# A change to a kernel

A Trainium2 kernel in raw Bass. Each change is traced through the code before it is run; then its result is given, and at the end why.

## The inputs

From the reference program:

~~~python
kernel_name = 'mk_adaln_ffn_d1_seqx_r8_d6c93b'
~~~

The reference program's inputs, by name, type and shape:

~~~text
x: float32 [8, 128, 128]
itok_B_0_8: int32 [8]
L0_cond_W1: float32 [10, 128, 32]
L0_cond_b1: float32 [10, 32]
L0_cond_W2: float32 [10, 32, 128]
L0_cond_b2: float32 [10, 128]
L0_cond_gamma: float32 [10, 128]
L0_cond_beta: float32 [10, 128]
L0_ffn_router_w: float32 [8, 128]
L0_ffn_expert_gate: float32 [8, 128, 256]
L0_ffn_expert_up: float32 [8, 128, 256]
L0_ffn_expert_down: float32 [8, 256, 128]
L0_ffn_shared_gate: float32 [128, 256]
L0_ffn_shared_up: float32 [128, 256]
L0_ffn_shared_down: float32 [256, 128]
~~~

## The kernel

This version passes the check below. Lines that stand in the diff are not repeated here, as marked.

~~~python
from contextlib import ExitStack
import concourse.bass as bass
from concourse import mybir
from concourse.alu_op_type import AluOpType as ALU
P = 128
F32 = mybir.dt.float32
BF16 = mybir.dt.bfloat16
I32 = mybir.dt.int32
U32 = mybir.dt.uint32
ACT = mybir.ActivationFunctionType
AX_X = mybir.AxisListType.X
LN_EPS = 1e-5
def adaln_moe_kernel(nc, x, ids, w1, b1, w2, b2, gamma, beta, router_w,
                     expert_gate, expert_up, expert_down, shared_gate, shared_up, shared_down, out):
    B, S, H = x.shape
    L, _, A = w1.shape
    E, _, FF = expert_gate.shape
    K2 = FF // P
    T = B * S
    assert S == P and H == P and K2 == 2
    GROUPS = 2
    GB = B // GROUPS
    OVER = (T - P) // P
    TILES = E + OVER
    ROW = H + 1
    NO_TOKEN = 4 * T
    slots_x = nc.dram_tensor("slots_x", (TILES * P, ROW), F32, kind="Internal").ap()
    slots_r = nc.dram_tensor("slots_r", (TILES * P, H), F32, kind="Internal").ap()
    out_rows = out.rearrange("b s h -> (b s) h")
    with ExitStack() as ctx:
        def sb(name, shape, dt=F32):
            return ctx.enter_context(nc.sbuf_tensor(name, shape, dt))
        def sem(name):
            return ctx.enter_context(nc.semaphore(name))
        bank = [ctx.enter_context(nc.psum_tensor(f"bank{i}", [P, 512], F32)) for i in range(8)]
        ident = sb("ident", [P, P])
        tri = sb("tri", [P, P], BF16)
        ones = sb("ones", [P, P], BF16)
        rev = sb("rev", [P, E])
        before = sb("before", [E, E], BF16)
# ... lines 41 to 47 stand in the diff
        ids_sb = sb("ids_sb", [L, B], I32)
        w1_all = sb("w1_all", [P, L, A])
        w2_all = sb("w2_all", [A + 1, L, H])
        b1_rows = sb("b1_rows", [L, A])
        gamma_rows = sb("gamma_rows", [L, H])
        beta_rows = sb("beta_rows", [L, H])
        rw_rows = sb("rw_rows", [E, H])
        gu_sh = sb("gu_sh", [P, 2, FF])
        down_sh = sb("down_sh", [P, K2, H])
        gu_ex = sb("gu_ex", [P, E, 2 * FF])
        down_ex = sb("down_ex", [P, E, K2, H])
        lang_hot = sb("lang_hot", [L, B])
        params = sb("params", [P, 3 * B + E])
# ... lines 61 to 67 stand in the diff
        eps = sb("eps", [P, 1])
        rstd = sb("rstd", [P, B])
        z = sb("z", [P, B, H])
        nT = sb("nT", [P, B, S])
        top = sb("top", [P, B])
        score = sb("score", [P, B])
        is_top = sb("is_top", [P, B, E])
        ranked = sb("ranked", [P, B, E])
        first = sb("first", [P, B])
        hot = sb("hot", [P, B, E], BF16)
        over_k = sb("over_k", [E, OVER])
        over_n = sb("over_n", [E, 1], BF16)
        base = sb("base", [P, B])
        place_hot = sb("place_hot", [P, B, E])
        place = sb("place", [P, B])
        slot_fix = sb("slot_fix", [P, B])
        shift_hot = sb("shift_hot", [P, B, E])
        shift = sb("shift", [P, B])
        shifted = sb("shifted", [P, B])
        slot = sb("slot", [P, B], U32)
        past = sb("past", [1, OVER, E - 1])
        over_ex_f = sb("over_ex_f", [1, OVER])
        over_ex = sb("over_ex", [1, OVER], I32)
        x_rows = sb("x_rows", [P, B, ROW])
        sg = sb("sg", [P, 2, 512])
        hs = sb("hs", [P, K2, T])
        r_rows = sb("r_rows", [P, B, H])
        slot_x = sb("slot_x", [P, TILES, ROW])
# ... lines 96 to 113 stand in the diff
        slot_done, over_ex_done = sem("slot_done"), sem("over_ex_done")
        n_ps, x_rows_done = sem("n_ps"), sem("x_rows_done")
        fill_x, fill_r, x_out, r_out = sem("fill_x"), sem("fill_r"), sem("x_out"), sem("r_out")
        sg_ps, su_ps, sg_done, hs_done = sem("sg_ps"), sem("su_ps"), sem("sg_done"), sem("hs_done")
        sd_ps, r_done = sem("sd_ps"), sem("r_done")
        X_PIECES = [(0, 1), (1, 4), (4, 9), (9, TILES)]
        R_PIECES = [(0, 4), (4, TILES)]
        slot_x_in = [sem(f"slot_x_in{i}") for i in range(len(X_PIECES))]
        slot_r_in = [sem(f"slot_r_in{i}") for i in range(len(R_PIECES))]
        exT_ps, exT_done, gu_ps, eg_done = sem("exT_ps"), sem("exT_done"), sem("gu_ps"), sem("eg_done")
        eh_done, ehT_ps, ehT_done = sem("eh_done"), sem("ehT_ps"), sem("ehT_done")
        y_ps, y_done = sem("y_ps"), sem("y_done")
        y_out = [sem(f"y_out{i}") for i in range(4)]
        def piece_of(pieces, j):
# ... lines 128 to 133 stand in the diff
                regs = [engine.alloc_register(f"{row.name}_{k}") for k in range(i, min(i + 4, n))]
                engine.reg_load(regs, row[0:1, i:i + len(regs)])
                values += [engine.snap(r, min_val=0, max_val=high) for r in regs]
            return values
        block = ctx.enter_context(nc.Block())
        @block.sync
# ... lines 140 to 148 stand in the diff
            sp.dma_start(rw_rows[:], router_w).then_inc(par_in, 16)
            sp.wait_ge(dve_const, 2)
            sp.dma_start(slots_x.rearrange("(j p) w -> p j w", p=P),
                         empty_row[:].unsqueeze(1).to_broadcast([P, TILES, ROW])).then_inc(fill_x, 16)
            sp.dma_start(gu_sh[:, 0, :], shared_gate).then_inc(sh_in, 16)
            sp.dma_start(gu_sh[:, 1, :], shared_up).then_inc(sh_in, 16)
            sp.dma_start(down_sh[:], shared_down.rearrange("(k p) h -> p k h", p=P)).then_inc(sh_in, 16)
            sp.dma_start(slots_r.rearrange("(j p) h -> p j h", p=P),
                         empty_row[:, 0:H].unsqueeze(1).to_broadcast([P, TILES, H])).then_inc(fill_r, 16)
            sp.dma_start(gu_ex[:, :, 0:FF], expert_gate.rearrange("e d f -> d e f")).then_inc(gu_in, 16)
            sp.dma_start(gu_ex[:, :, FF:2 * FF], expert_up.rearrange("e d f -> d e f")).then_inc(gu_in, 16)
            sp.dma_start(down_ex[:], expert_down.rearrange("e (k p) h -> p e k h", p=P)).then_inc(down_in, 16)
            sp.wait_ge(x_out, 16 * B)
            for i, (a, b) in enumerate(X_PIECES):
                sp.dma_start(slot_x[:, a:b, :], slots_x[a * P:b * P, :].rearrange("(j p) w -> p j w", p=P)
                             ).then_inc(slot_x_in[i], 16)
            sp.wait_ge(r_out, 16 * B)
            for i, (a, b) in enumerate(R_PIECES):
                sp.dma_start(slot_r[:, a:b, :], slots_r[a * P:b * P, :].rearrange("(j p) h -> p j h", p=P)
                             ).then_inc(slot_r_in[i], 16)
        @block.gpsimd
        def _(pool):
            nc.gpsimd.memset(ident[:], 0.0).then_inc(pool_const, 1)
            pool.wait_ge(pool_const, 1)
            nc.gpsimd.affine_select(out=ident[:], in_=ident[:], compare_op=ALU.not_equal, fill=1.0, base=0,
                                    pattern=[[-1, P]], channel_multiplier=1).then_inc(pool_const, 1)
            nc.gpsimd.iota(lang_no[:], [[0, 1]], base=0, channel_multiplier=1,
                           allow_small_or_imprecise_dtypes=True).then_inc(pool_const, 1)
# ... lines 177 to 184 stand in the diff
            nc.gpsimd.affine_select(out=tri[:], in_=tri[:], compare_op=ALU.is_gt, fill=0.0, base=0,
                                    pattern=[[1, P]], channel_multiplier=-1).then_inc(pool_const, 1)
            nc.gpsimd.affine_select(out=before[:], in_=before[:], compare_op=ALU.is_gt, fill=0.0, base=0,
                                    pattern=[[1, E]], channel_multiplier=-1).then_inc(pool_const, 1)
            nc.gpsimd.iota(rev[:], [[-1, E]], base=E, channel_multiplier=0,
                           allow_small_or_imprecise_dtypes=True).then_inc(pool_const, 1)
            nc.gpsimd.iota(behind[:], [[-P, E]], base=P * (E - 1), channel_multiplier=0,
                           allow_small_or_imprecise_dtypes=True).then_inc(pool_const, 1)
            nc.gpsimd.iota(thresholds[:], [[P, OVER]], base=P, channel_multiplier=0,
                           allow_small_or_imprecise_dtypes=True).then_inc(pool_const, 1)
            nc.gpsimd.iota(bounds[:], [[P, OVER], [-P, E - 1]], base=P * (E - 2), channel_multiplier=0,
                           allow_small_or_imprecise_dtypes=True).then_inc(pool_const, 1)
            nc.gpsimd.iota(x_rows[:, :, H].bitcast(I32), [[P, B]], base=0, channel_multiplier=1).then_inc(pool_const, 1)
            pool.wait_ge(pool_const, 12)
            pool.wait_ge(fill_x, 16)
            pool.wait_ge(slot_done, 1)
            for b in range(B):
                pool.wait_ge(x_rows_done, b + 1)
                nc.gpsimd.indirect_dma_start(
                    out=slots_x, out_offset=bass.IndirectOffsetOnAxis(ap=slot[:, b:b + 1], axis=0),
                    in_=x_rows[:, b, :], in_offset=None).then_inc(x_out, 16)
            pool.wait_ge(fill_r, 16)
            for b in range(B):
                pool.wait_ge(r_done, b // GB + 1)
                nc.gpsimd.indirect_dma_start(
                    out=slots_r, out_offset=bass.IndirectOffsetOnAxis(ap=slot[:, b:b + 1], axis=0),
                    in_=r_rows[:, b, :], in_offset=None).then_inc(r_out, 16)
            for j in range(TILES):
                pool.wait_ge(slot_x_in[piece_of(X_PIECES, j)], 16)
                pool.wait_ge(y_done, j + 1)
                nc.gpsimd.indirect_dma_start(
                    out=out_rows,
                    out_offset=bass.IndirectOffsetOnAxis(ap=slot_x[:, j, H:H + 1].bitcast(U32), axis=0),
                    in_=y[:, j % 4, :], in_offset=None, bounds_check=T - 1, oob_is_err=False,
                ).then_inc(y_out[j % 4], 16)
            for i in range(4):
                pool.wait_ge(y_out[i], 16 * len(range(i, TILES, 4)))
        @block.tensor
# ... lines 223 to 275 stand in the diff
                last.then_inc(n_ps, 1)
            pe.wait_ge(pool_const, 12)
            pe.wait_ge(dve_const, 3)
            pe.wait_ge(hot_done, 1)
            for b in range(B):
                last = nc.tensor.matmul(bank[7][0:E, 0:1], hot[:, b, :], ones[:, 0:1], start=(b == 0), stop=(b == B - 1))
            last.then_inc(count_ps, 1)
            nc.tensor.matmul(bank[2][:, 0:B * E], tri[:], hot[:], start=True, stop=False, skip_group_check=True)
            for b in range(B - 1):
                last = nc.tensor.matmul(bank[2][:, (b + 1) * E:B * E], ones[:],
                                        hot[:, b:b + 1, :].to_broadcast([P, B - 1 - b, E]),
                                        start=False, stop=(b == B - 2), skip_group_check=True)
            last.then_inc(pos_ps, 1)
            nc.tensor.matmul(bank[5][:, 0:E], ones[0:1, :], behind[:], start=True, stop=False)
            pe.wait_ge(over_n_done, 1)
            nc.tensor.matmul(bank[5][:, 0:E], over_n[:].to_broadcast([E, P]), before[:],
                             start=False, stop=True).then_inc(shift_ps, 1)
            pe.wait_ge(sh_in, 48)
            for s in range(GROUPS):
                for k in range(K2):
                    i = s * K2 + k
                    if i >= 2:
                        pe.wait_ge(hs_done, i - 1)
                    for u in range(2):
                        nc.tensor.matmul(bank[SH_BANKS[k][u]][:], gu_sh[:, u, k * P:(k + 1) * P],
                                         nT[:, s * GB:(s + 1) * GB, :], start=True, stop=True
                                         ).then_inc(su_ps if u else sg_ps, 1)
            for g in range(GROUPS):
                pe.wait_ge(hs_done, K2 * (g + 1))
                pe.wait_ge(x_rows_done, GB * (g + 1))
                for b in range(g * GB, (g + 1) * GB):
                    for k in range(K2):
                        last = nc.tensor.matmul(bank[3 + 3 * g][:, (b % GB) * H:(b % GB + 1) * H],
                                                hs[:, k, b * S:(b + 1) * S], down_sh[:, k, :],
                                                start=(k == 0), stop=(k == K2 - 1))
                last.then_inc(sd_ps, 1)
            def turn_x(j):
                pe.wait_ge(slot_x_in[piece_of(X_PIECES, j)], 16)
# ... lines 314 to 344 stand in the diff
            pe.wait_ge(hs_done, K2 * GROUPS)
            pe.wait_ge(r_done, GROUPS)
            for j in range(TILES + 2):
# ... lines 348 to 364 stand in the diff
                act.wait_ge(xT_ps, g + 1)
# ... lines 366 to 384 stand in the diff
            for b in range(B):
                act.wait_ge(n_ps, b // GB + 1)
                nc.scalar.activation(x_rows[:, b, 0:H], bank[3 + 3 * (b // GB)][:, (b % GB) * H:(b % GB + 1) * H], ACT.Copy,
                                     scale=score[:, b:b + 1]).then_inc(x_rows_done, 1)
            for i in range(GROUPS * K2):
                act.wait_ge(sg_ps, i + 1)
                if i >= 2:
                    act.wait_ge(hs_done, i - 1)
                nc.scalar.activation(sg[:, i % 2, :], bank[SH_BANKS[i % K2][0]][:], ACT.Silu).then_inc(sg_done, 1)
            def x_evacuate(j):
                act.wait_ge(exT_ps, j + 1)
                if j >= 2:
                    act.wait_ge(gu_ps, j - 1)
# ... lines 398 to 409 stand in the diff
            nc.vector.memset(eps[:], LN_EPS).then_inc(warm_set, 1)
            nc.vector.memset(hT[A:A + 1, :, :], 1.0).then_inc(dve_const, 1)
            nc.vector.memset(empty_row[:, 0:H], 0.0)
            nc.vector.memset(empty_row[:, H:ROW].bitcast(I32), NO_TOKEN).then_inc(dve_const, 1)
            nc.vector.memset(ones[:], 1.0).then_inc(dve_const, 1)
# ... lines 415 to 432 stand in the diff
            def normalize(g):
                dve.wait_ge(std_done, g + 1)
# ... lines 435 to 448 stand in the diff
            nc.vector.tensor_reduce(top[:], logits, AX_X, ALU.max).then_inc(top_done, 1)
            dve.wait_ge(top_done, 1)
            nc.vector.tensor_tensor(is_top[:], logits, top[:].unsqueeze(2).to_broadcast([P, B, E]),
                                    ALU.is_equal).then_inc(route, 1)
            dve.wait_ge(route, 1)
            nc.vector.tensor_tensor(ranked[:], is_top[:], rev[:].unsqueeze(1).to_broadcast([P, B, E]),
                                    ALU.mult).then_inc(route, 1)
            dve.wait_ge(route, 2)
            nc.vector.tensor_reduce(first[:], ranked[:], AX_X, ALU.max).then_inc(route, 1)
            dve.wait_ge(route, 3)
            nc.vector.tensor_tensor(hot[:], ranked[:], first[:].unsqueeze(2).to_broadcast([P, B, E]),
                                    ALU.is_equal).then_inc(hot_done, 1)
            nc.vector.tensor_scalar(base[:], first[:], -float(P), float(P * E), ALU.mult, ALU.add).then_inc(route, 1)
            dve.wait_ge(count_ps, 1)
            nc.vector.tensor_scalar(over_k[:], thresholds[:], bank[7][0:E, 0:1], None, ALU.is_lt, ALU.add,
                                    accum_out=over_n[:]).then_inc(over_n_done, 1)
            dve.wait_ge(pos_ps, 1)
            dve.wait_ge(hot_done, 1)
            before_me = bank[2][:, 0:B * E].rearrange("p (b e) -> p b e", b=B)
            nc.vector.tensor_tensor(place_hot[:], before_me, hot[:], ALU.mult).then_inc(pos_read, 1)
            dve.wait_ge(pos_read, 1)
            nc.vector.tensor_reduce(place[:], place_hot[:], AX_X, ALU.add).then_inc(route, 1)
            dve.wait_ge(shift_ps, 1)
            nc.vector.tensor_tensor(shift_hot[:], hot[:], bank[5][:, 0:E].unsqueeze(1).to_broadcast([P, B, E]),
                                    ALU.mult).then_inc(route, 1)
            dve.wait_ge(route, 5)
            nc.vector.tensor_tensor(slot_fix[:], place[:], base[:], ALU.add).then_inc(route, 1)
            dve.wait_ge(route, 6)
            nc.vector.tensor_reduce(shift[:], shift_hot[:], AX_X, ALU.add).then_inc(route, 1)
            dve.wait_ge(route, 8)
            nc.vector.scalar_tensor_tensor(out=shifted[:], in0=place[:], scalar=float(P), in1=shift[:],
                                           op0=ALU.is_ge, op1=ALU.mult).then_inc(route, 1)
            dve.wait_ge(route, 9)
            nc.vector.tensor_tensor(slot[:], slot_fix[:], shifted[:], ALU.add).then_inc(slot_done, 1)
            nc.vector.tensor_tensor(past[:], bank[5][0:1, 1:E].unsqueeze(1).to_broadcast([1, OVER, E - 1]), bounds[:],
                                    ALU.is_le).then_inc(route, 1)
            dve.wait_ge(route, 10)
            nc.vector.tensor_reduce(over_ex_f[:], past[:], AX_X, ALU.add).then_inc(route, 1)
            dve.wait_ge(route, 11)
            nc.vector.tensor_copy(over_ex[:], over_ex_f[:]).then_inc(over_ex_done, 1)
            for i in range(GROUPS * K2):
                s, k = i // K2, i % K2
                dve.wait_ge(sg_done, i + 1)
                dve.wait_ge(su_ps, i + 1)
                nc.vector.tensor_tensor(hs[:, k, s * 512:(s + 1) * 512], sg[:, i % 2, :], bank[SH_BANKS[k][1]][:],
                                        ALU.mult).then_inc(hs_done, 1)
            for g in range(GROUPS):
                dve.wait_ge(sd_ps, g + 1)
                nc.vector.tensor_tensor(r_rows[:, g * GB:(g + 1) * GB, :], bank[3 + 3 * g][:],
# ... lines 498 to 506 stand in the diff
                dve.wait_ge(slot_r_in[piece_of(R_PIECES, j)], 16)
                if j >= 4:
                    dve.wait_ge(y_out[j % 4], 16 * (j // 4))
# ... lines 510 to 525 stand in the diff
        "L0_ffn_shared_gate", "L0_ffn_shared_up", "L0_ffn_shared_down"]
def kernel(**inputs):
    import numpy as _np
    import concourse.bacc as _bacc
    from concourse import mybir as _mybir
    from concourse.bass_utils import run_bass_kernel_spmd as _run
    nc = _bacc.Bacc("TRN2", target_bir_lowering=False, num_devices=1)
    arrays, args = {}, []
    for name in _INS:
        a = _np.ascontiguousarray(inputs[name])
        arrays[f"in_{name}_dram"] = a
        args.append(nc.dram_tensor(f"in_{name}_dram", a.shape, _mybir.dt.from_np(a.dtype), kind="ExternalInput").ap())
    out = nc.dram_tensor("out_dram", inputs["x"].shape, _mybir.dt.float32, kind="ExternalOutput").ap()
    adaln_moe_kernel(nc, *args, out)
    r = _run(nc, [arrays], core_ids=[0])
    return r.results[0]["out_dram"]
~~~

## The check

Each version is built for the chip and then run in the instruction-level simulator with its race detector on. The run must end, and the outputs must be finite and agree with the reference within bounds. A version can fail by a data race, a semaphore race, a deadlock, NaN or inf, wrong values, a read of memory that it has not written, or a refusal by the build. The simulator fills memory that was never written with NaN and refuses most reads of bytes that still belong to an earlier tile.

## Change 1, to the kernel above

~~~diff
--- before.py
+++ after.py
@@ -41,7 +41,7 @@
         behind = sb("behind", [1, E], BF16)
         thresholds = sb("thresholds", [E, OVER])
         bounds = sb("bounds", [1, OVER, E - 1])
-        warm = sb("warm", [P, 512], BF16)
+        warm = sb("warm", [P, P], BF16)
         lang_no = sb("lang_no", [P, 1])
         empty_row = sb("empty_row", [P, ROW])
         x_tok = sb("x_tok", [P, B, H])
@@ -61,7 +61,6 @@
         w1_sel = sb("w1_sel", [P, B, A])
         xT = sb("xT", [P, B, S])
         hT = sb("hT", [A + 1, B, S])
-        v = sb("v", [P, B, H])
         stats = sb("stats", [P, B, 6])
         mv = sb("mv", [P, B, 2])
         std = sb("std", [P, B])
@@ -96,18 +95,19 @@
         slot_r = sb("slot_r", [P, TILES, H])
         exT = sb("exT", [P, 2, P])
         eg = sb("eg", [P, 2, FF])
-        eh = sb("eh", [P, 2, FF])
+        eh = sb("eh", [P, 3, FF])
         ehT = sb("ehT", [P, 2, K2, P])
         y = sb("y", [P, 4, H])
-        x_in = [sem(f"x_in{i}") for i in range(3)]
+        x_in = [sem(f"x_in{i}") for i in range(2)]
         ids_in, w1_in, w2_in, par_in = sem("ids_in"), sem("w1_in"), sem("w2_in"), sem("par_in")
         sh_in, gu_in, down_in = sem("sh_in"), sem("gu_in"), sem("down_in")
         pool_const, dve_const = sem("pool_const"), sem("dve_const")
         lang_hot_done, params_ps, params_done = sem("lang_hot_done"), sem("params_ps"), sem("params_done")
-        w1_sel_done, xT_ps, xT_done = sem("w1_sel_done"), sem("xT_ps"), sem("xT_done")
-        hT_ps, hT_done, ad_ps, v_done = sem("hT_ps"), sem("hT_done"), sem("ad_ps"), sem("v_done")
+        w1_even, w1_odd, xT_ps, xT_done = sem("w1_even"), sem("w1_odd"), sem("xT_ps"), sem("xT_done")
+        hT_ps, hT_even, hT_odd, v_ps = sem("hT_ps"), sem("hT_even"), sem("hT_odd"), sem("v_ps")
         stats_done, mv_done, std_done, rstd_done = sem("stats_done"), sem("mv_done"), sem("std_done"), sem("rstd_done")
-        z_done, zT_ps, nT_done = sem("z_done"), sem("zT_ps"), sem("nT_done")
+        z_done, zT_ps = sem("z_done"), sem("zT_ps")
+        nT_done = [sem(f"nT_done{g}") for g in range(2)]
         logits_ps, top_done, score_done = sem("logits_ps"), sem("top_done"), sem("score_done")
         route, hot_done, pos_ps, pos_read = sem("route"), sem("hot_done"), sem("pos_ps"), sem("pos_read")
         count_ps, over_n_done, shift_ps, warm_set = sem("count_ps"), sem("over_n_done"), sem("shift_ps"), sem("warm_set")
@@ -128,6 +128,10 @@
             return next(i for i, (a, b) in enumerate(pieces) if a <= j < b)
         EX_X, EX_GU, EX_H, EX_Y = (2, 5), (0, 1), (4, 7), (3, 6)
         SH_BANKS = [(0, 1), (4, 7)]
+        def h_place(b):
+            bk = bank[(2, 3, 6, 7)[2 * (b // GB) + b % 2]]
+            at = (b % GB) // 2
+            return bk[0:A, at * S:(at + 1) * S]
         def load_numbers(engine, row, n, high):
             values = []
             for i in range(0, n, 4):
@@ -140,9 +144,10 @@
         def _(sp):
             xr = x.rearrange("b s h -> s b h")
             sp.dma_start(ids_sb[:], ids.rearrange("(a b) -> a b", a=1).to_broadcast([L, B])).then_inc(ids_in, 16)
-            sp.dma_start(x_tok[:, 0:2, :], xr[:, 0:2, :]).then_inc(x_in[0], 16)
-            sp.dma_start(w1_all[:], w1.rearrange("l h a -> h l a")).then_inc(w1_in, 16)
-            sp.dma_start(x_tok[:, 4:8, :], xr[:, 4:8, :]).then_inc(x_in[2], 16)
+            sp.dma_start(x_tok[:, 0:GB, :], xr[:, 0:GB, :]).then_inc(x_in[0], 16)
+            sp.dma_start(x_tok[:, GB:B, :], xr[:, GB:B, :]).then_inc(x_in[1], 16)
+            sp.dma_start(b1_rows[:], b1).then_inc(par_in, 16)
+            sp.dma_start(w2_all[0:A, :, :], w2.rearrange("l a h -> a l h")).then_inc(w2_in, 16)
             sp.dma_start(w2_all[A:A + 1, :, :], b2.rearrange("(a l) h -> a l h", a=1)).then_inc(w2_in, 16)
             sp.dma_start(gamma_rows[:], gamma).then_inc(par_in, 16)
             sp.dma_start(beta_rows[:], beta).then_inc(par_in, 16)
@@ -177,8 +182,8 @@
             pool.wait_ge(ids_in, 16)
             lang = load_numbers(nc.gpsimd, ids_sb, B, L - 1)
             pool.wait_ge(w1_in, 16)
-            for b in range(B):
-                nc.gpsimd.tensor_copy(w1_sel[:, b:b + 1, :], w1_all[:, bass.ds(lang[b], 1), :]).then_inc(w1_sel_done, 1)
+            for b in range(0, B, 2):
+                nc.gpsimd.tensor_copy(w1_sel[:, b:b + 1, :], w1_all[:, bass.ds(lang[b], 1), :]).then_inc(w1_even, 1)
             nc.gpsimd.memset(tri[:], 1.0).then_inc(pool_const, 1)
             nc.gpsimd.memset(before[:], float(P)).then_inc(pool_const, 1)
             pool.wait_ge(pool_const, 5)
@@ -223,53 +228,65 @@
         def _(pe):
             def keep_warm(n):
                 for _ in range(n):
-                    nc.tensor.matmul(bank[7][:], warm[:, 0:P], warm[:], start=True, stop=True)
+                    nc.tensor.matmul(bank[7][:], warm[:], warm[:].unsqueeze(1).to_broadcast([P, 4, P]), start=True, stop=True)
             pe.wait_ge(warm_set, 1)
-            keep_warm(6)
+            keep_warm(7)
             pe.wait_ge(pool_const, 2)
             for g in range(GROUPS):
-                for b in range(g * GB, (g + 1) * GB):
-                    if b in (0, 2, 4):
-                        pe.wait_ge(x_in[b // 2], 16)
+                pe.wait_ge(x_in[g], 16)
+                for b in range(g * GB, (g + 1) * GB):
                     last = nc.tensor.transpose(bank[g][:, (b % GB) * S:(b % GB + 1) * S], x_tok[:, b, :], ident[:])
                 last.then_inc(xT_ps, 1)
+            lang = load_numbers(nc.tensor, ids_sb, B, L - 1)
+            keep_warm(1)
+            for g in range(GROUPS):
+                pe.wait_ge(xT_done, g + 1)
+                for b in range(g * GB, (g + 1) * GB):
+                    nc.tensor.matmul(bank[4 + g][:, (b % GB) * H:(b % GB + 1) * H], xT[:, b, :], ident[:],
+                                     start=(b % GB == 0), stop=False, skip_group_check=True)
+            for g in range(GROUPS):
+                for b in [*range(g * GB, (g + 1) * GB, 2), *range(g * GB + 1, (g + 1) * GB, 2)]:
+                    pe.wait_ge(w1_odd if b % 2 else w1_even, b // 2 + 1)
+                    last = nc.tensor.matmul(h_place(b), w1_sel[:, b, :], xT[:, b, :], start=True, stop=True)
+                    if b % GB >= GB - 2:
+                        last.then_inc(hT_ps, 1)
                 if g == 0:
-                    keep_warm(3)
-            for g in range(GROUPS):
-                pe.wait_ge(xT_done, g + 1)
-                for b in range(g * GB, (g + 1) * GB):
-                    pe.wait_ge(w1_sel_done, b + 1)
-                    last = nc.tensor.matmul(bank[2 + g][0:A, (b % GB) * S:(b % GB + 1) * S], w1_sel[:, b, :],
-                                            xT[:, b, :], start=True, stop=True)
-                last.then_inc(hT_ps, 1)
-                if g == 0:
-                    pe.wait_ge(par_in, 64)
+                    pe.wait_ge(par_in, 16)
                     pe.wait_ge(lang_hot_done, 1)
-                    nc.tensor.matmul(bank[6][0:A, 2 * B:3 * B], b1_rows[:], lang_hot[:], start=True, stop=True)
-                    nc.tensor.matmul(bank[6][:, 0:B], gamma_rows[:], lang_hot[:], start=True, stop=True)
-                    nc.tensor.matmul(bank[6][:, B:2 * B], beta_rows[:], lang_hot[:], start=True, stop=True)
-                    nc.tensor.transpose(bank[6][:, 3 * B:3 * B + E], rw_rows[:], ident[0:E, 0:E]).then_inc(params_ps, 1)
-            lang = load_numbers(nc.tensor, ids_sb, B, L - 1)
+                    nc.tensor.matmul(bank[0][0:A, 2 * B:3 * B], b1_rows[:], lang_hot[:], start=True, stop=True
+                                     ).then_inc(params_ps, 1)
             pe.wait_ge(w2_in, 32)
             pe.wait_ge(dve_const, 1)
             for g in range(GROUPS):
                 for b in range(g * GB, (g + 1) * GB):
-                    pe.wait_ge(hT_done, b + 1)
+                    pe.wait_ge(hT_odd if b % 2 else hT_even, b // 2 + 1)
                     last = nc.tensor.matmul(bank[4 + g][:, (b % GB) * H:(b % GB + 1) * H], hT[:, b, :],
-                                            w2_all[:, bass.ds(lang[b], 1), :], start=True, stop=True)
-                last.then_inc(ad_ps, 1)
+                                            w2_all[:, bass.ds(lang[b], 1), :], start=False, stop=(b % GB == GB - 1),
+                                            skip_group_check=True)
+                last.then_inc(v_ps, 1)
+            pe.wait_ge(par_in, 64)
+            pe.wait_ge(params_done, 1)
+            nc.tensor.matmul(bank[0][:, 0:B], gamma_rows[:], lang_hot[:], start=True, stop=True)
+            nc.tensor.matmul(bank[0][:, B:2 * B], beta_rows[:], lang_hot[:], start=True, stop=True)
+            nc.tensor.transpose(bank[0][:, 3 * B:3 * B + E], rw_rows[:], ident[0:E, 0:E]).then_inc(params_ps, 1)
             keep_warm(8)
+            pe.wait_ge(params_done, 2)
+            def router(g):
+                for b in range(g * GB, (g + 1) * GB):
+                    pe.wait_ge(nT_done[g], b % GB + 1)
+                    last = nc.tensor.matmul(bank[2][:, b * E:(b + 1) * E], nT[:, b, :], params[:, 3 * B:3 * B + E],
+                                            start=True, stop=True)
+                return last
             for g in range(GROUPS):
                 for b in range(g * GB, (g + 1) * GB):
                     pe.wait_ge(z_done, b + 1)
                     last = nc.tensor.transpose(bank[g][:, (b % GB) * S:(b % GB + 1) * S], z[:, b, :], ident[:])
                 last.then_inc(zT_ps, 1)
-                keep_warm(5)
-            for b in range(B):
-                pe.wait_ge(nT_done, b + 1)
-                last = nc.tensor.matmul(bank[2][:, b * E:(b + 1) * E], nT[:, b, :], params[:, 3 * B:3 * B + E],
-                                        start=True, stop=True)
-            last.then_inc(logits_ps, 1)
+                if g == 0:
+                    keep_warm(3)
+            router(0)
+            keep_warm(1)
+            router(1).then_inc(logits_ps, 1)
             for g in range(GROUPS):
                 for b in range(g * GB, (g + 1) * GB):
                     last = nc.tensor.transpose(bank[3 + 3 * g][:, (b % GB) * H:(b % GB + 1) * H], nT[:, b, :], ident[:])
@@ -314,31 +331,43 @@
                 if j >= 2:
                     pe.wait_ge(exT_done, j - 1)
                 nc.tensor.transpose(bank[EX_X[j % 2]][:, 0:P], slot_x[:, j, 0:H], ident[:]).then_inc(exT_ps, 1)
-            def gate_up(j, e):
+            def gate_up(j):
                 pe.wait_ge(exT_done, j + 1)
                 if j >= 2:
                     pe.wait_ge(eh_done, j - 1)
-                nc.tensor.matmul(bank[EX_GU[j % 2]][:], exT[:, j % 2, :], gu_ex[:, bass.ds(e, 1), :],
-                                 start=True, stop=True).then_inc(gu_ps, 1)
+                if j < E:
+                    for i in range(2 * K2):
+                        last = nc.tensor.matmul(bank[EX_GU[j % 2]][:, i * P:(i + 1) * P],
+                                                gu_ex[:, j, i * P:(i + 1) * P], exT[:, j % 2, :], start=True, stop=True)
+                else:
+                    last = nc.tensor.matmul(bank[EX_GU[j % 2]][:], exT[:, j % 2, :], gu_ex[:, bass.ds(expert[j], 1), :],
+                                            start=True, stop=True)
+                last.then_inc(gu_ps, 1)
             def turn_h(j):
+                o = j - E
                 pe.wait_ge(eh_done, j + 1)
-                if j >= 2:
-                    pe.wait_ge(ehT_done, j - 1)
+                if o >= 2:
+                    pe.wait_ge(ehT_done, o - 1)
                 for k in range(K2):
-                    last = nc.tensor.transpose(bank[EX_H[j % 2]][:, k * P:(k + 1) * P], eh[:, j % 2, k * P:(k + 1) * P],
+                    last = nc.tensor.transpose(bank[EX_H[j % 2]][:, k * P:(k + 1) * P], eh[:, j % 3, k * P:(k + 1) * P],
                                                ident[:])
                 last.then_inc(ehT_ps, 1)
-            def down(j, e):
-                pe.wait_ge(ehT_done, j + 1)
+            def down(j):
+                if j < E:
+                    pe.wait_ge(eh_done, j + 1)
+                else:
+                    pe.wait_ge(ehT_done, j - E + 1)
                 if j >= 2:
                     pe.wait_ge(y_done, j - 1)
                 for k in range(K2):
-                    last = nc.tensor.matmul(bank[EX_Y[j % 2]][:, 0:H], ehT[:, j % 2, k, :], down_ex[:, bass.ds(e, 1), k, :],
+                    hidden = eh[:, j % 3, k * P:(k + 1) * P] if j < E else ehT[:, j % 2, k, :]
+                    last = nc.tensor.matmul(bank[EX_Y[j % 2]][:, 0:H], hidden, down_ex[:, bass.ds(expert[j], 1), k, :],
                                             start=(k == 0), stop=(k == K2 - 1))
                 last.then_inc(y_ps, 1)
             expert = list(range(E))
             pe.wait_ge(over_ex_done, 1)
             expert += [nc.tensor.value_load(over_ex[0:1, i:i + 1], min_val=0, max_val=E - 1) for i in range(OVER)]
+            keep_warm(14)
             turn_x(0)
             pe.wait_ge(gu_in, 32)
             pe.wait_ge(down_in, 16)
@@ -348,17 +377,14 @@
                 if j + 1 < TILES:
                     turn_x(j + 1)
                 if j < TILES:
-                    gate_up(j, expert[j])
+                    gate_up(j)
                 if 2 <= j:
-                    down(j - 2, expert[j - 2])
-                if 1 <= j <= TILES:
+                    down(j - 2)
+                if E <= j - 1 < TILES:
                     turn_h(j - 1)
         @block.scalar
         def _(act):
-            xr = x.rearrange("b s h -> s b h")
-            act.dma_start(x_tok[:, 2:4, :], xr[:, 2:4, :]).then_inc(x_in[1], 16)
-            act.dma_start(w2_all[0:A, :, :], w2.rearrange("l a h -> a l h")).then_inc(w2_in, 16)
-            act.dma_start(b1_rows[:], b1).then_inc(par_in, 16)
+            act.dma_start(w1_all[:], w1.rearrange("l h a -> h l a")).then_inc(w1_in, 16)
             act.wait_ge(warm_set, 2)
             nc.scalar.activation(std[:, 0:1], eps[:], ACT.Sqrt)
             for g in range(GROUPS):
@@ -366,19 +392,19 @@
                 nc.scalar.activation(xT[:, g * GB:(g + 1) * GB, :], bank[g][:], ACT.Copy).then_inc(xT_done, 1)
             act.wait_ge(params_done, 1)
             for g in range(GROUPS):
-                act.wait_ge(hT_ps, g + 1)
-                for b in range(g * GB, (g + 1) * GB):
-                    nc.scalar.activation(hT[0:A, b, :], bank[2 + g][0:A, (b % GB) * S:(b % GB + 1) * S], ACT.Relu,
-                                         bias=params[0:A, 2 * B + b:2 * B + b + 1]).then_inc(hT_done, 1)
-            act.wait_ge(params_done, 2)
+                act.wait_ge(hT_ps, 2 * g + 1)
+                for b in range(g * GB, (g + 1) * GB, 2):
+                    nc.scalar.activation(hT[0:A, b, :], h_place(b), ACT.Relu,
+                                         bias=params[0:A, 2 * B + b:2 * B + b + 1]).then_inc(hT_even, 1)
             for g in range(GROUPS):
                 act.wait_ge(mv_done, (g + 1) * GB)
                 nc.scalar.activation(std[:, g * GB:(g + 1) * GB], mv[:, g * GB:(g + 1) * GB, 1], ACT.Sqrt, bias=eps[:]
                                      ).then_inc(std_done, 1)
-                act.wait_ge(zT_ps, g + 1)
-                for b in range(g * GB, (g + 1) * GB):
-                    nc.scalar.activation(nT[:, b, :], bank[g][:, (b % GB) * S:(b % GB + 1) * S], ACT.Identity,
-                                         scale=params[:, b:b + 1], bias=params[:, B + b:B + b + 1]).then_inc(nT_done, 1)
+            act.wait_ge(params_done, 2)
+            act.wait_ge(zT_ps, 1)
+            for b in range(GB):
+                nc.scalar.activation(nT[:, b, :], bank[0][:, b * S:(b + 1) * S], ACT.Identity,
+                                     scale=params[:, b:b + 1], bias=params[:, B + b:B + b + 1]).then_inc(nT_done[0], 1)
             act.wait_ge(top_done, 1)
             nc.scalar.activation(score[:], top[:], ACT.Sigmoid).then_inc(score_done, 1)
             act.wait_ge(score_done, 1)
@@ -398,12 +424,12 @@
                 nc.scalar.activation(exT[:, j % 2, :], bank[EX_X[j % 2]][:, 0:P], ACT.Copy).then_inc(exT_done, 1)
             x_evacuate(0)
             for j in range(TILES):
+                if j + 1 < TILES:
+                    x_evacuate(j + 1)
                 act.wait_ge(gu_ps, j + 1)
                 if j >= 2:
                     act.wait_ge(eh_done, j - 1)
                 nc.scalar.activation(eg[:, j % 2, :], bank[EX_GU[j % 2]][:, 0:FF], ACT.Silu).then_inc(eg_done, 1)
-                if j + 1 < TILES:
-                    x_evacuate(j + 1)
         @block.vector
         def _(dve):
             nc.vector.memset(warm[:], 0.0).then_inc(warm_set, 1)
@@ -415,18 +441,23 @@
             dve.wait_ge(ids_in, 16)
             dve.wait_ge(pool_const, 3)
             nc.vector.tensor_scalar(lang_hot[:], ids_sb[:], lang_no[0:L, :], None, ALU.is_equal).then_inc(lang_hot_done, 1)
+            lang = load_numbers(nc.vector, ids_sb, B, L - 1)
+            dve.wait_ge(w1_in, 16)
+            for b in range(1, B, 2):
+                nc.vector.tensor_copy(w1_sel[:, b:b + 1, :], w1_all[:, bass.ds(lang[b], 1), :]).then_inc(w1_odd, 1)
             dve.wait_ge(params_ps, 1)
-            nc.vector.tensor_copy(params[0:A, 2 * B:3 * B], bank[6][0:A, 2 * B:3 * B]).then_inc(params_done, 1)
-            nc.vector.tensor_copy(params[:, 0:2 * B], bank[6][:, 0:2 * B])
-            nc.vector.tensor_copy(params[:, 3 * B:3 * B + E], bank[6][:, 3 * B:3 * B + E]).then_inc(params_done, 1)
-            def add_x(g):
-                dve.wait_ge(ad_ps, g + 1)
-                nc.vector.tensor_tensor(v[:, g * GB:(g + 1) * GB, :], bank[4 + g][:],
-                                        x_tok[:, g * GB:(g + 1) * GB, :], ALU.add).then_inc(v_done, 1)
+            nc.vector.tensor_copy(params[0:A, 2 * B:3 * B], bank[0][0:A, 2 * B:3 * B]).then_inc(params_done, 1)
+            dve.wait_ge(params_done, 1)
+            for g in range(GROUPS):
+                dve.wait_ge(hT_ps, 2 * g + 2)
+                for b in range(g * GB + 1, (g + 1) * GB, 2):
+                    nc.vector.tensor_scalar(hT[0:A, b, :], h_place(b), params[0:A, 2 * B + b:2 * B + b + 1], 0.0,
+                                            ALU.add, ALU.max).then_inc(hT_odd, 1)
             def statistics(g):
-                dve.wait_ge(v_done, g + 1)
-                for b in range(g * GB, (g + 1) * GB):
-                    nc.vector.bn_stats(stats[:, b, :], v[:, b, :]).then_inc(stats_done, 1)
+                dve.wait_ge(v_ps, g + 1)
+                for b in range(g * GB, (g + 1) * GB):
+                    nc.vector.bn_stats(stats[:, b, :], bank[4 + g][:, (b % GB) * H:(b % GB + 1) * H]
+                                       ).then_inc(stats_done, 1)
                 for b in range(g * GB, (g + 1) * GB):
                     dve.wait_ge(stats_done, b + 1)
                     nc.vector.bn_aggr(mv[:, b, :], stats[:, b, :]).then_inc(mv_done, 1)
@@ -435,14 +466,21 @@
                 nc.vector.reciprocal(rstd[:, g * GB:(g + 1) * GB], std[:, g * GB:(g + 1) * GB]).then_inc(rstd_done, 1)
                 dve.wait_ge(rstd_done, g + 1)
                 for b in range(g * GB, (g + 1) * GB):
-                    nc.vector.tensor_scalar(z[:, b, :], v[:, b, :], mv[:, b, 0:1], rstd[:, b:b + 1],
-                                            ALU.subtract, ALU.mult).then_inc(z_done, 1)
-            add_x(0)
+                    nc.vector.tensor_scalar(z[:, b, :], bank[4 + g][:, (b % GB) * H:(b % GB + 1) * H],
+                                            mv[:, b, 0:1], rstd[:, b:b + 1], ALU.subtract, ALU.mult).then_inc(z_done, 1)
             statistics(0)
-            add_x(1)
+            dve.wait_ge(params_ps, 2)
+            nc.vector.tensor_copy(params[:, 0:2 * B], bank[0][:, 0:2 * B])
+            nc.vector.tensor_copy(params[:, 3 * B:3 * B + E], bank[0][:, 3 * B:3 * B + E]).then_inc(params_done, 1)
+            statistics(1)
             normalize(0)
-            statistics(1)
             normalize(1)
+            dve.wait_ge(params_done, 2)
+            dve.wait_ge(zT_ps, 2)
+            for b in range(GB, B):
+                nc.vector.tensor_scalar(nT[:, b, :], bank[1][:, (b % GB) * S:(b % GB + 1) * S],
+                                        params[:, b:b + 1], params[:, B + b:B + b + 1], ALU.mult, ALU.add
+                                        ).then_inc(nT_done[1], 1)
             dve.wait_ge(logits_ps, 1)
             dve.wait_ge(pool_const, 12)
             logits = bank[2][:, 0:B * E].rearrange("p (b e) -> p b e", b=B)
@@ -498,9 +536,12 @@
                                         x_tok[:, g * GB:(g + 1) * GB, :], ALU.add).then_inc(r_done, 1)
             def gated(j):
                 dve.wait_ge(eg_done, j + 1)
-                if j >= 2:
-                    dve.wait_ge(ehT_ps, j - 1)
-                nc.vector.tensor_tensor(eh[:, j % 2, :], eg[:, j % 2, :], bank[EX_GU[j % 2]][:, FF:2 * FF],
+                if j >= 3:
+                    if j - 3 < E:
+                        dve.wait_ge(y_ps, j - 2)
+                    else:
+                        dve.wait_ge(ehT_ps, j - 3 - E + 1)
+                nc.vector.tensor_tensor(eh[:, j % 3, :], eg[:, j % 2, :], bank[EX_GU[j % 2]][:, FF:2 * FF],
                                         ALU.mult).then_inc(eh_done, 1)
             def finish(j):
                 dve.wait_ge(y_ps, j + 1)
@@ -510,16 +551,16 @@
                 nc.vector.tensor_tensor(y[:, j % 4, :], bank[EX_Y[j % 2]][:, 0:H], slot_r[:, j, :],
                                         ALU.add).then_inc(y_done, 1)
             def h_evacuate(j):
-                dve.wait_ge(ehT_ps, j + 1)
-                if j >= 2:
+                dve.wait_ge(ehT_ps, j - E + 1)
+                if j - E >= 2:
                     dve.wait_ge(y_ps, j - 1)
                 nc.vector.tensor_copy(ehT[:, j % 2, :, :], bank[EX_H[j % 2]][:, 0:FF]).then_inc(ehT_done, 1)
-            for j in range(1, TILES + 3):
-                if j <= TILES:
-                    gated(j - 1)
-                if 2 <= j < TILES + 2:
+            for j in range(TILES + 2):
+                if j >= 2:
                     finish(j - 2)
-                if j <= TILES:
+                if j < TILES:
+                    gated(j)
+                if E <= j - 1 < TILES:
                     h_evacuate(j - 1)
 _INS = ["x", "itok_B_0_8", "L0_cond_W1", "L0_cond_b1", "L0_cond_W2", "L0_cond_b2", "L0_cond_gamma", "L0_cond_beta",
         "L0_ffn_router_w", "L0_ffn_expert_gate", "L0_ffn_expert_up", "L0_ffn_expert_down",
~~~

### Trace

1. Hunks in order.
- Buffers: `warm` becomes [P,P], `v` goes, `eh` gets 3 slots.
- Semaphores: `x_in` is 2 long; `w1_sel_done`, `hT_done` and `nT_done` are split; `v_ps` replaces `ad_ps`/`v_done`.
- `h_place` spreads the hidden layer over banks 2, 3, 6, 7.
- SP: x moves in two DMAs, with `b1_rows` and `w2_all` moved here. ACT now loads `w1_all`.
- Pool copies the even `w1_sel` entries and DVE the odd ones.
- PE: `load_numbers` moves up, x is added in PSUM banks 4 and 5, params go to bank 0, and the router is split.
- Experts: tiles j < E compute the hidden layer already transposed; only later tiles turn it.
- ACT: half of relu, half of nT, reordered `x_evacuate`.
- DVE: the other halves, statistics from PSUM, and a new tile loop order.

2. Sizes. `x_tok[:, 4:8, :]` in the old code gives B = 8, so GB = 4. The slices `s * 512` give T = 1024 and OVER = 7. `v` frees 4 KiB, `warm` frees 768 bytes, and `eh` gains 1 KiB. Space shrinks.

3. x accumulation. `start=(b % GB == 0)` clears the bits of bank 4+g over all four quadrants. Slices 1 to 3 then overwrite where bits are clear and set them. The later w2 matmuls have `start=False` and add onto x. The Trainium skill's PSUM page states that one first matmul per bank with disjoint columns is sound. No other matmul writes banks 4 or 5 in between, so the sum is x plus the projection.

4. hT placement. For g = 0 the order is b = 0, 2, 1, 3, with increments at b = 2 and b = 3. `hT_ps` 1 means bank 2 is complete; 2 means bank 3 is. ACT waits `2 * g + 1` and DVE `2 * g + 2`, so each reads its own bank while PE writes another. For g = 1 the banks are 6 and 7 at counts 3 and 4. `keep_warm(8)` writes bank 7 only after PE has waited `hT_odd` up to 4, which closes that reader.

5. Bank 0. The b1 matmul writes after `xT_done` 2, so the ACT read of bank 0 is over. Gamma and beta follow `params_done` 1. The z transposes follow `pe.wait_ge(params_done, 2)`. DVE waits `params_ps` 2 after `statistics(0)`, which needs only `v_ps` 1; there is no cycle.

6. nT halves. ACT reads bank 0 after `zT_ps` 1 and DVE reads bank 1 after `zT_ps` 2, with counters `nT_done[0]` and `nT_done[1]`. Each counter has one writer engine, and `router(g)` waits up to 4 on its own. `router` writes bank 2, whose ACT reader finished under `hT_even` 4.

7. Moved read: `lang = load_numbers(nc.tensor, ids_sb, B, L - 1)`. Who orders it after the DMA into `ids_sb`? That DMA increments `ids_in`. The new PE stream up to this line is fully printed: `pe.wait_ge(warm_set, 1)`, `keep_warm(7)`, `pe.wait_ge(pool_const, 2)`, then `pe.wait_ge(x_in[g], 16)` for g = 0 and 1. `warm_set` 1 is raised by the first DVE memset. `pool_const` 2 is raised by the memset and `affine_select` of `ident`, before Pool's `pool.wait_ge(ids_in, 16)`. `load_numbers` itself contains `alloc_register`, `reg_load` and `snap`, with no wait.

8. Was it covered before? Yes: PE had waited `w1_sel_done` up to 8, which Pool raises after its `ids_in` wait, and `lang_hot_done`, which DVE raises after `dve.wait_ge(ids_in, 16)`. Both now come after the load on PE. The remaining link is that the ids DMA is issued on SP before the x DMAs whose `x_in` PE waits for. The Trainium skill's DMA page states that completion is not FIFO per issuing engine and that a later DMA's full count says nothing about an earlier DMA's engines. So the write of `ids_sb` and the PE register load are unordered: a data race.

9. `pe.wait_ge(par_in, 16)`. Four DMAs raise `par_in`: `b1_rows`, `gamma_rows`, `beta_rows`, `rw_rows`, all from SP with no wait between them. The old wait was 64, the full total. A count of 16 can be made of pieces from several of them, so `b1_rows` may not have landed. The Trainium skill's DMA page describes exactly this for two DMAs in flight sharing one semaphore. This is a semaphore race, reached on PE after the group 0 hidden matmuls, so later than step 7. The later wait for 64 is sound.

10. Other loads. `w2_in` 32 is the full total of two DMAs. `w1_in` is one DMA; Pool and DVE both wait 16. DVE's `load_numbers` follows `dve.wait_ge(ids_in, 16)`, so that reader is ordered.

11. Statistics and z. `bn_stats` reads bank 4+g after `v_ps` g+1. `normalize(0)` now follows `statistics(1)`; ACT's `std_done` needs `mv_done` 4, then 8, both raised already. z uses one PSUM tensor and SBUF scalars, which is legal. PE rewrites banks 4 and 5 only after `z_done` 8.

12. Experts, j < E. Four matmuls give [ff, token] chunks gate0, gate1, up0, up1 in one bank. Silu covers columns 0:FF and the product uses FF:2*FF, so `eh` chunk k is the stationary operand for `down_ex` chunk k. The shapes agree. `eh` slot reuse: gated(3) waits `y_ps` 1, which is down(0); gated(11) waits `ehT_ps` 1, which is turn_h(8).

13. Expert liveness. PE trip 2 is turn_x(3), gate_up(2) with `eh_done` 1, then down(0) with `eh_done` 1. DVE trip 2 is finish(0) with `y_ps` 1, then gated(2). At j = 10, down(8) waits `ehT_done` 1, raised by DVE trip 9 after turn_h(8) in PE trip 9. On the last trip j = 16, down(14) waits `ehT_done` 7 from DVE trip 15. ACT's `x_evacuate(j + 1)` waits `gu_ps` j, already issued. Nothing cycles. `keep_warm(14)` on bank 7 comes after `hs_done` 4.

14. Weighing. Two orders are missing, and both lean on the SP queue finishing DMAs in issue order: `ids_sb` read without `ids_in`, and `par_in` at 16 of 64. The first is met earlier in the PE stream, on every schedule, and involves a plain write and read that nothing orders. The semaphore fault follows. The forecast is a data race on `ids_sb`, with some chance that the `par_in` wait is named first, or that the detector credits queue order.

Verdict before the run: it fails with a data race (chance of passing: 15 in 100).

### Result

The version failed with a semaphore race.

~~~text
SemaphoreRace: PE (I-350) waits for semaphore $105 par_in >= 16, which can be met by SP (I-55) (incremented it to 16) and also by SP (I-60) (incremented it to 64): on hardware the wait may pass after either.
~~~

## Trying a fix

Step 9 found this fault: PE I-350 is `pe.wait_ge(par_in, 16)`, which SP I-55 (to 16) or I-60 (to 64) can satisfy. `b1_rows` needs its own semaphore, leaving 48 on `par_in`. Step 7's missing `ids_in` wait on PE is mended too.

~~~diff
--- before.py
+++ after.py
@@ -101,4 +101,5 @@
         x_in = [sem(f"x_in{i}") for i in range(2)]
         ids_in, w1_in, w2_in, par_in = sem("ids_in"), sem("w1_in"), sem("w2_in"), sem("par_in")
+        b1_in = sem("b1_in")
         sh_in, gu_in, down_in = sem("sh_in"), sem("gu_in"), sem("down_in")
         pool_const, dve_const = sem("pool_const"), sem("dve_const")
@@ -147,5 +148,5 @@
             sp.dma_start(x_tok[:, 0:GB, :], xr[:, 0:GB, :]).then_inc(x_in[0], 16)
             sp.dma_start(x_tok[:, GB:B, :], xr[:, GB:B, :]).then_inc(x_in[1], 16)
-            sp.dma_start(b1_rows[:], b1).then_inc(par_in, 16)
+            sp.dma_start(b1_rows[:], b1).then_inc(b1_in, 16)
             sp.dma_start(w2_all[0:A, :, :], w2.rearrange("l a h -> a l h")).then_inc(w2_in, 16)
             sp.dma_start(w2_all[A:A + 1, :, :], b2.rearrange("(a l) h -> a l h", a=1)).then_inc(w2_in, 16)
@@ -238,4 +239,5 @@
                     last = nc.tensor.transpose(bank[g][:, (b % GB) * S:(b % GB + 1) * S], x_tok[:, b, :], ident[:])
                 last.then_inc(xT_ps, 1)
+            pe.wait_ge(ids_in, 16)
             lang = load_numbers(nc.tensor, ids_sb, B, L - 1)
             keep_warm(1)
@@ -252,5 +254,5 @@
                         last.then_inc(hT_ps, 1)
                 if g == 0:
-                    pe.wait_ge(par_in, 16)
+                    pe.wait_ge(b1_in, 16)
                     pe.wait_ge(lang_hot_done, 1)
                     nc.tensor.matmul(bank[0][0:A, 2 * B:3 * B], b1_rows[:], lang_hot[:], start=True, stop=True
@@ -265,5 +267,5 @@
                                             skip_group_check=True)
                 last.then_inc(v_ps, 1)
-            pe.wait_ge(par_in, 64)
+            pe.wait_ge(par_in, 48)
             pe.wait_ge(params_done, 1)
             nc.tensor.matmul(bank[0][:, 0:B], gamma_rows[:], lang_hot[:], start=True, stop=True)
~~~

`b1_in` has one DMA, so 16 means that `b1_rows` has landed. The three DMAs left on `par_in` total 48, the new later wait. `ids_in` at 16 orders the PE register load. Both semaphores are raised without waiting on PE, so no cycle arises. The risks are one more semaphore and a hidden fault in the accumulation in banks 4 and 5 or in the expert loop; steps 3 and 10 to 13 hold, so passing is likely. Chance of passing: 85 in 100.

The patched version passed the check.

The run confirms that `b1_in` at 16 and `par_in` at 48 clear the reported race, and no second fault showed; the patched version was not run on a chip. The patch cures the fault and keeps the early b1 matmul, at the price of one semaphore. The `ids_in` wait on PE was not tested alone, so its need is not proven by the run. It gives up only the freedom to load the registers before the ids arrive.

## Why change 1 failed

A wait that gates one of several DMAs in flight on a shared semaphore identifies none of them below their full total. The message states the rule, and the Trainium skill's DMA page gives the hardware side: engines post their increments separately. On a chip PE could multiply `b1_rows` before it has landed. Before the change, PE waited for all four loads ahead of the b1 matmul.

The trace in hindsight. Step 9 reached the real fault, with the right lines and page. Step 14 ranked it second, and that ranking went wrong. It put the `ids_sb` pair first because PE meets that read earlier, "on every schedule", and so forecast a data race, leaving only "some chance" that the `par_in` wait would be named first. The `par_in` fault was plain from the counts without any timing.

The failing run named only `par_in`, although the PE register load stands earlier in the PE stream. Whether the check credits queue order, does not track this load or only names the other fault first is not shown, and the patched version adds the wait together with the other mend. Step 8 stretches the page. The page says that a later DMA on one engine tells nothing of an earlier DMA's other engines, but also that each engine's increment lands only after every earlier write from that engine. The first x DMA spans 128 partitions and so uses all 16 engines, and it follows the ids DMA on the SP queue. By that account `x_in[0]` at 16 also covers the write of `ids_sb`, so the "unordered" of step 8 and the "nothing orders" of step 14 are not borne out. The added `ids_in` wait makes the order explicit and does not lean on how the x DMA is spread.

Steps 12 and 13 used E = 8 without deriving it.

To carry over. When a wait on a semaphore shared by several DMAs in flight stands below their full total to gate one of them, and nothing orders the others after the wait or after that DMA's completion, treat it as a semaphore race: give that DMA its own semaphore, and recount the total for those that remain.
